# A change to a kernel

A Trainium2 kernel in Tile. Each change is traced through the code before it is run; then its result is given, and at the end why.

## The inputs

From the reference program:

~~~python
kernel_name = 'mk_adj_preln_d2_adj_128_641b36'
def setup_inputs(seed: int = 0):
    np.random.seed(seed)
    _w = jnp.asarray
    def _rec_inputs():
        import jax
        import jax.numpy as jnp
        _gk = jax.random.key(seed)
        x = -0.003407 + 1.001 * jax.random.normal(jax.random.fold_in(_gk, 1), (3327, 128), jnp.float32)
        _a = jax.random.bernoulli(jax.random.fold_in(_gk, 2), 0.00961827, (3327, 3327))
        _a = jnp.logical_or(_a, jnp.swapaxes(_a, -1, -2))
        _a = jnp.logical_or(_a, jnp.eye(3327, dtype=bool))
        _af = _a.astype(jnp.float32)
        _af = _af * jax.random.uniform(jax.random.fold_in(_gk, 3), (3327, 3327), jnp.float32, 0.05, 1)
        adj = _af
        return x, adj
    x, adj = _rec_inputs()
    def _L0_gnn_setup():
        import jax, jax.numpy as jnp
        import numpy as np
        N = 1024
        IN_DIM = 128
        OUT_DIM = 128
        HEADS = 4
        def _gatv2_head(x, A_shape, w1, w2, a, Wlin):
            x1 = x @ w1
            x2 = x @ w2
            E = jax.nn.leaky_relu(x1[:, None, :] + x2[None, :, :], negative_slope=0.01)
            s = E @ a
            s = jnp.tanh(s / 8.0) * 8.0
            s = jnp.exp(s) * A_shape
            s = s / jnp.sum(s, axis=-1, keepdims=True)
            out = s @ x @ Wlin.T
            return jax.nn.leaky_relu(out, negative_slope=0.01)
        key = jax.random.key(seed)
        ks = jax.random.split(key, 7)
        x = jax.random.normal(ks[0], (N, IN_DIM), dtype=jnp.float32)
        A_shape = jax.random.uniform(ks[1], (N, N), dtype=jnp.float32)
        w1 = jax.random.normal(ks[2], (HEADS, IN_DIM, OUT_DIM), dtype=jnp.float32)
        w2 = jax.random.normal(ks[3], (HEADS, IN_DIM, OUT_DIM), dtype=jnp.float32)
        a = jax.random.normal(ks[4], (HEADS, OUT_DIM), dtype=jnp.float32)
        Wlin = jax.random.normal(ks[5], (HEADS, OUT_DIM, IN_DIM), dtype=jnp.float32) * (1.0 / np.sqrt(IN_DIM))
        w = jax.random.normal(ks[6], (OUT_DIM * HEADS, OUT_DIM), dtype=jnp.float32)
        return {'x': x, 'A_shape': A_shape, 'w1': w1, 'w2': w2, 'a': a, 'Wlin': Wlin, 'w': w}
    _L0_gnn_all = _L0_gnn_setup()
    _L0_gnn_in = {k: v for k, v in _L0_gnn_all.items() if k in ('w1', 'w2', 'a', 'Wlin', 'w', )}
    del _L0_gnn_all
    def _L1_gnn_setup():
        import jax, jax.numpy as jnp
        import numpy as np
        N = 8192
        IN_DIM = 128
        OUT_DIM = 128
        EDGE_P = 0.002
        key = jax.random.key(seed)
        k1, k2, k3, k4 = jax.random.split(key, 4)
        H = jax.random.normal(k1, (N, IN_DIM), dtype=jnp.float32)
        A = (jax.random.uniform(k2, (N, N)) < EDGE_P).astype(jnp.float32)
        limit = np.sqrt(6.0 / (IN_DIM + OUT_DIM)).astype(np.float32)
        W = jax.random.uniform(k3, (OUT_DIM, IN_DIM), minval=-limit, maxval=limit, dtype=jnp.float32)
        bound = 1.0 / np.sqrt(IN_DIM)
        b = jax.random.uniform(k4, (OUT_DIM,), minval=-bound, maxval=bound, dtype=jnp.float32)
        return {'H': H, 'A': A, 'W': W, 'b': b}
    _L1_gnn_all = _L1_gnn_setup()
    _L1_gnn_in = {k: v for k, v in _L1_gnn_all.items() if k in ('W', 'b', )}
    del _L1_gnn_all
    return {
        "x": x,
        "adj": adj,
        "L0_gnn_w1": _L0_gnn_in["w1"],
        "L0_gnn_w2": _L0_gnn_in["w2"],
        "L0_gnn_a": _L0_gnn_in["a"],
        "L0_gnn_Wlin": _L0_gnn_in["Wlin"],
        "L0_gnn_w": _L0_gnn_in["w"],
        "L1_gnn_W": _L1_gnn_in["W"],
        "L1_gnn_b": _L1_gnn_in["b"],
    }
~~~

## The kernel

This version passes the check below. Parts that the changes do not touch are left out, as marked.

~~~python
from contextlib import ExitStack
import concourse.bass as bass
import concourse.tile as tile
from concourse import mybir
from concourse.bass import ds
from concourse.masks import make_identity
from concourse._compat import with_exitstack
F32 = mybir.dt.float32
AF = mybir.ActivationFunctionType
OP = mybir.AluOpType
AX = mybir.AxisListType
PSUM = bass.MemoryType.PSUM
P = 128
SLOPE = 0.01
CAP = 8.0
EPS = 1e-5
BANK = 512
# ... lines 18 to 28 left out
def _norm_relu(nc, pool, out, x):
# ... lines 30 to 36 left out
    sq = pool.tile(big, F32, name="ln_sq")
# ... lines 38 to 41 left out
    nc.vector.tensor_scalar(var, sqs, 1.0 / d, EPS, op0=OP.mult, op1=OP.add)
    rstd = pool.tile([P, nb], F32, name="ln_rstd")
    _inv_sqrt(nc, pool, rstd, var)
    nc.vector.scalar_tensor_tensor(out, out, 0.0, rstd[:, :, None].to_broadcast(big), op0=OP.max, op1=OP.mult)
SLOTS = 32
# ... lines 47 to 54 stand in the diff
    H = w1.shape[0]
    NB = NP // P
    BIG = [P, NB, D]
    parts, at = [], 0
    while at < NP:
# ... lines 60 to 66 left out
    with ExitStack() as l0:
        res = l0.enter_context(tc.tile_pool(name="d_res", bufs=1))
        h_sb = res.tile(BIG, F32, name="d_h")
        hT = res.tile([P, NP], F32, name="d_hT")
# ... lines 71 to 76 left out
        sel = res.tile([P, H, 63], F32, name="d_sel")
        nc.scalar.dma_start(w1_sb, w1.rearrange("h k d -> k h d"))
        nc.scalar.dma_start(w_sb, w.rearrange("(h k) d -> k h d", k=P))
        with tc.tile_pool(name="d_pre", bufs=1) as pre, tc.tile_pool(
            name="d_pre_ps", bufs=4, space=PSUM
        ) as pre_ps:
            w2_sb = pre.tile([P, H, D], F32, name="d_w2")
# ... lines 84 to 99 left out
            for b0 in range(0, NB, 4):
# ... lines 101 to 105 left out
                for h in range(H):
                    px = pre_ps.tile([P, BANK], F32, name="d_pre_x")
# ... lines 108 to 114 left out
        ps_tr = l0.enter_context(tc.tile_pool(name="d_ps_tr", bufs=1, space=PSUM))
        ps_acc = l0.enter_context(tc.tile_pool(name="d_ps_acc", bufs=1, space=PSUM))
        x_flat = x_sb.rearrange("p b d -> p (b d)")
        with tc.For_i(0, NB, 1) as ib:
# ... lines 119 to 133 left out
            for h in range(H):
                s = spool.tile([P, NP], F32, name="d_s")
                for c0, width in parts:
# ... lines 137 to 140 left out
                    for m in range(32):
                        rs = []
# ... lines 143 to 180 left out
                po = ps_tr.tile([P, 4, P], F32, name="d_tr")
# ... lines 182 to 193 left out
def _sparse_layers(tc, nc, x, adj, w1, w2, a, wlin, w, gw, gb_sb, gwT, x_sb, dinv, flag, ident, out):
    NP, D = x.shape
    H = w1.shape[0]
    NB = NP // P
    BIG = [P, NB, D]
# ... lines 199 to 209 stand in the diff
        AT_d = dram.tile([NS * NP, 4 * P], F32, name="AT_d")
        w1_sb = res.tile([P, H, D], F32, name="w1_sb")
        w2_sb = res.tile([P, H, D], F32, name="w2_sb")
        wlinT = res.tile([P, H, D], F32, name="wlinT")
        w_sb = res.tile([P, H, D], F32, name="w_sb")
# ... lines 215 to 221 stand in the diff
        qmask = res.tile([P, 8], F32, name="qmask")
        hoff = res.tile([P, 2], F32, name="hoff")
        ones = res.tile([P, P], F32, name="ones")
        lower = res.tile([P, P], F32, name="lower")
        rowid = res.tile([P, 1], F32, name="rowid")
# ... lines 227 to 241 left out
        nc.gpsimd.affine_select(qmask, qmask, [[16, 8]], OP.is_ge, 0.0, base=15, channel_multiplier=-1)
        nc.gpsimd.affine_select(lower, ones, [[1, P]], OP.is_gt, 0.0, base=0, channel_multiplier=-1)
        nc.gpsimd.affine_select(lower[:, HALF:], lower[:, HALF:], [[0, HALF]], OP.is_ge, 0.0, base=-HALF, channel_multiplier=1)
        pa = l0.enter_context(tc.tile_pool(name="pa", bufs=1))
        pb = l0.enter_context(tc.tile_pool(name="pb", bufs=2))
        pat = l0.enter_context(tc.tile_pool(name="pat", bufs=2))
# ... lines 248 to 260 stand in the diff
            nc.vector.tensor_scalar(yi, vi, 1, None, op0=OP.arith_shift_right)
            nc.vector.tensor_scalar(yi, yi, -1.0, float(0x5F3759DF), op0=OP.mult, op1=OP.add)
            yield
            q = pb.tile([P, n], F32, name="q")
# ... lines 265 to 269 left out
        def load(b):
            blks[b].adjb = pa.tile([P, NP], F32, name="adjb")
            nc.sync.dma_start(blks[b].adjb, adj[b * P:(b + 1) * P, :])
        def prep(b, k):
            adjb = blks[b].adjb
            hTb = pb.tile([P, P], F32, name="hTb")
            nc.sync.dma_start(hTb, hT_d[:, b * P:(b + 1) * P])
            csum = pb.tile([P, 4], F32, name="csum")
# ... lines 278 to 286 stand in the diff
                for q in range(n):
# ... lines 288 to 297 stand in the diff
            codes = None
            part = NP // 4
            for sgm in range(64):
                if sgm % 32 == 0:
                    codes = pa.tile([P, 2, part], mybir.dt.uint16, name="codes")
                    for i in range(2):
                        c0 = (sgm // 16 + i) * part
# ... lines 305 to 313 left out
                    tab_at += 4
            while tab_at < NB:
# ... lines 316 to 321 stand in the diff
            nc.vector.tensor_scalar(dv[:, :1], deg, 1.0, None, op0=OP.add)
            nc.vector.tensor_scalar(dv[:, 1:2], dv[:, :1], 0.0, None, op0=OP.is_gt)
            nc.vector.tensor_scalar(dv[:, 2:], dv[:, 1:2], -1.0, 1.0, op0=OP.mult, op1=OP.add)
            nc.vector.scalar_tensor_tensor(dv[:, :1], dv[:, :1], 0.0, dv[:, 2:], op0=OP.max, op1=OP.add)
# ... lines 326 to 335 left out
            lq = pb.tile([P, 4, 8, 16], F32, name="lq", bufs=1)
            nc.vector.tensor_tensor(lq, modsel.rearrange("p (q s) -> p q s", q=8)[:, None].to_broadcast([P, 4, 8, 16]),
# ... lines 338 to 350 stand in the diff
            for r in range(EXTRA // 8):
                top = lists[:, 64 + 8 * r:64 + 8 * r + 8]
# ... lines 353 to 358 left out
            some = pb.tile([P, EXTRA], F32, name="some")
            cnt = pb.tile([P, 1], F32, name="cnt")
            nc.vector.tensor_scalar(some, ext[:, :EXTRA], 0.0, None, op0=OP.is_gt, op1=OP.add, accum_out=cnt)
            nc.vector.tensor_copy(ext[:, 41:42], rowid)
            nc.vector.tensor_copy(ext[:, 42:42 + H], p_all[:, b, H:])
# ... lines 364 to 370 stand in the diff
            nc.vector.tensor_add(end, cnt, ext[:, 40:41])
            yield
            lsum = pb.tile([P, 1], F32, name="lsum")
            nc.vector.tensor_reduce(lsum, lists[:, :64 + EXTRA], AX.X, OP.add)
            miss = pb.tile([P, 1], F32, name="miss")
# ... lines 376 to 381 left out
            oi = pb.tile([P, 2 * OVT * P], F32, name="oi")
            nc.vector.tensor_scalar(oi, iota_e, ext[:, 40:41], None, op0=OP.is_ge)
            yield
            nc.vector.scalar_tensor_tensor(oi, iota_e, end, oi, op0=OP.is_lt, op1=OP.mult)
# ... lines 386 to 392 stand in the diff
            ex = pb.tile([P, 2 * OVT, 48], F32, name="ex")
            nc.scalar.copy(ex, ex_ps)
            yield
            rel = pb.tile([P, 2 * OVT], F32, name="rel")
            nc.vector.tensor_sub(rel, epos, ex[:, :, 40])
            big = [P, 2 * OVT, EXTRA]
            hit = pb.tile(big, F32, name="lq", bufs=1)
            nc.vector.tensor_tensor(hit, rel[:, :, None].to_broadcast(big), iota_e[:, None, :EXTRA].to_broadcast(big), OP.is_equal)
            yield
            nc.vector.tensor_mul(hit, hit, ex[:, :, :EXTRA])
# ... lines 403 to 420 stand in the diff
            nc.scalar.activation(x1n, pm[:, :H * P].rearrange("p (h i) -> p h i", h=H), AF.Copy, scale=-1.0)
            pmx = pb.tile([P, 16, H], F32, name="pmx")
            nc.vector.tensor_tensor(pmx, tmask[:, :, None].to_broadcast([P, 16, H]),
# ... lines 424 to 532 stand in the diff
            nc.vector.tensor_tensor(agn, ag[:, :, :D], rec[:, :, None].to_broadcast([P, 2, D]), OP.mult)
            yield
            yield
            pt = ps_tr.tile([P, 4, P], F32, name="tr")
# ... lines 537 to 545 left out
            po = ps_tr.tile([P, 4, P], F32, name="tr")
# ... lines 547 to 555 left out
            py = ps_tr.tile([P, 4, P], F32, name="tr")
            for h in range(H):
                nc.tensor.matmul(py[:, 0, :], outT[:, h, :], w_sb[:, h, :], start=(h == 0), stop=(h == H - 1))
            xn = pv.tile([P, D], F32, name="xn")
            st = pb.tile([P, 3], F32, name="st")
            nc.vector.scalar_tensor_tensor(xn, x_sb[:, b, :], 1.0, py[:, 0, :], op0=OP.mult, op1=OP.add, accum_out=st[:, :1])
# ... lines 562 to 570 stand in the diff
            nc.vector.tensor_copy(st[:, 2:], k.dv[:, :1])
            yield
            rs = pb.tile([P, 2], F32, name="rs")
            yield from inv_root(rs, st[:, 1:])
            nc.vector.tensor_scalar(cen, cen, 0.0, rs[:, :1], op0=OP.max, op1=OP.mult)
# ... lines 576 to 579 left out
            pt = ps_tr.tile([P, 4, P], F32, name="tr")
# ... lines 581 to 584 left out
            ph1 = ps_tr.tile([P, 4, P], F32, name="tr")
            nc.tensor.matmul(ph1[:, 0, :], sq, gwT, start=True, stop=True)
            nc.vector.tensor_add(cen, ph1[:, 0, :], gb_sb)
            nc.vector.tensor_scalar(x_sb[:, b, :], cen, dinv[:, b:b + 1], None, op0=OP.mult)
            yield
# ... lines 590 to 604 stand in the diff
                    if next(preps[b], "end") == "end":
                        done[b] = NPREP
                    else:
# ... lines 608 to 633 stand in the diff
                hi = min(n, lo + 4)
                eng = nc.scalar if k % 2 else nc.sync
                eng.dma_start(v[:, lo:hi, :w], AT_d[s * NP + (j0 + lo) * P:s * NP + (j0 + hi) * P, :w].rearrange("(j p) i -> p j i", p=P))
# ... lines 637 to 645 stand in the diff
            yield
# ... lines 647 to 669 stand in the diff
                ending.append(strip_out(s, po))
            for e in ending:
# ... lines 672 to 677 stand in the diff
            nc.gpsimd.affine_select(rq3, ones[:, :1].to_broadcast([P, 8, 16]), [[-1, 8], [-8, 16]], OP.is_equal, 0.0,
                                    base=0, channel_multiplier=1)
            rq = pre.tile([P, 8], F32, name="rq")
            nc.vector.tensor_reduce(rq, rq3, AX.X, OP.add)
            nc.vector.tensor_copy(modsel.rearrange("p (q s) -> p q s", q=8), rq[:, :, None].to_broadcast([P, 8, 16]))
            wlin_sb = pre.tile([P, H, D], F32, name="wlin_sb")
            nc.scalar.dma_start(wlin_sb, wlin.rearrange("h o d -> o h d"))
            a_sb = pre.tile([H, D], F32, name="a_sb")
            nc.scalar.dma_start(a_sb, a)
            gw_sb = pre.tile([P, D], F32, name="gw_sb")
            nc.scalar.dma_start(gw_sb, gw)
# ... lines 689 to 699 stand in the diff
            nc.vector.tensor_copy(aT, pt[:, 1, :H])
            nc.vector.memset(sel, 0.0)
            nc.vector.tensor_scalar(sel[:, :, 31], aT, 1.0 - SLOPE, None, op0=OP.mult)
            wa = pre.tile([P, 3 * H], F32, name="wa")
            prod = pre.tile([P, H, D], F32, name="prod")
            nc.vector.tensor_mul(prod, w2_sb, a_bc)
            nc.vector.tensor_reduce(wa[:, :H], prod, AX.X, OP.add)
            nc.vector.tensor_mul(prod, w1_sb, a_bc)
# ... lines 708 to 715 stand in the diff
            nc.vector.tensor_scalar(tot, tot, 1.0 / D, None, op0=OP.mult)
            nc.vector.tensor_sub(cen, x_sb, tot[:, :, None].to_broadcast(BIG))
            sq = pre.tile(BIG, F32, name="sq")
            nc.scalar.activation(sq, cen, AF.Square)
            var = pre.tile([P, NB], F32, name="var")
            nc.vector.tensor_reduce(var, sq, AX.X, OP.add)
# ... lines 722 to 756 stand in the diff
            n = len(groups)
            for i in range(-1, n + 1):
                if i + 1 < n:
                    b, hb, m = groups[i + 1]
                    ht[i + 1] = stage_t(blks[b], hb, m)
                    slot()
                if 0 <= i < n:
                    b, hb, m = groups[i]
                    rs[i] = stage_z(blks[b], hb, m, ht.pop(i), slot)
# ... lines 766 to 777 stand in the diff
            for _ in lay:
                fetch()
def _dense_layer1(tc, nc, adj, gb_sb, gwT, x_sb, dinv, ident, out):
    NP = adj.shape[0]
    NB = NP // P
    D = gwT.shape[1]
    BIG = [P, NB, D]
    with ExitStack() as l1:
        res = l1.enter_context(tc.tile_pool(name="res1", bufs=1))
# ... lines 787 to 789 left out
        ps_o = l1.enter_context(tc.tile_pool(name="ps_o", bufs=2, space=PSUM))
# ... lines 791 to 793 left out
        for b0 in range(0, NB, 4):
            n = min(4, NB - b0)
            pt = ps_t.tile([P, 4, P], F32, name="pt")
# ... lines 797 to 800 left out
            for k in range(n):
                po = ps_o.tile([P, D], F32, name="po")
# ... lines 803 to 805 left out
        for ib in range(NB):
            adjb = apool.tile([P, NP], F32, name="adj1")
            nc.sync.dma_start(adjb, adj[ib * P:(ib + 1) * P, :])
            po = ps_o.tile([P, D], F32, name="po")
            for j0 in range(0, NB, 4):
                n = min(4, NB - j0)
                pt = ps_t.tile([P, 4, P], F32, name="pt")
# ... lines 813 to 842 left out
):
    nc = tc.nc
    NP, D = x.shape
    NB = NP // P
    BIG = [P, NB, D]
    const = ctx.enter_context(tc.tile_pool(name="const", bufs=1))
    ident = const.tile([P, P], F32, name="ident")
# ... lines 850 to 861 left out
    with tc.tile_pool(name="chk", bufs=1) as chk, tc.tile_pool(name="chk_ps", bufs=1, space=PSUM) as chk_ps:
# ... lines 863 to 872 left out
_N, _D = 3327, 128
_NPAD = 3328
def kernel(x, adj, L0_gnn_w1, L0_gnn_w2, L0_gnn_a, L0_gnn_Wlin, L0_gnn_w, L1_gnn_W, L1_gnn_b):
# ... lines 876 to 891 left out
    for name, v in given.items():
        v = _np.ascontiguousarray(v)
        arrays[f"in_{name}_dram"] = v
        args.append(nc.dram_tensor(f"in_{name}_dram", v.shape, mybir.dt.from_np(v.dtype), kind="ExternalInput").ap())
    args.append(nc.dram_tensor("out_0_dram", (_NPAD, _D), F32, kind="ExternalOutput").ap())
# ... lines 897 to 900 left out
~~~

## The check

Each version is built for the chip and then run in the instruction-level simulator with its race detector on. The run must end, and the outputs must be finite and agree with the reference within bounds. A version can fail by a data race, a semaphore race, a deadlock, NaN or inf, wrong values, a read of memory that it has not written, or a refusal by the build. The simulator fills memory that was never written with NaN and refuses most reads of bytes that still belong to an earlier tile. Tile gives a tile its slot at its first write; tiles of one tag take their slots in the order in which the code first writes them, while other ready work may be reordered; a deadlock over slots is found when the kernel is built.

## Change 1, to the kernel above

~~~diff
--- before.py
+++ after.py
@@ -47,8 +47,10 @@
 EXTRA = 40
 HALF = 64
 OVT = 3
-ROW = 198
+ROW = 720
+UNIT = 240
 FEAT = 64
+PROJ = 208
 WORK = 133
 def _dense_layer0(tc, nc, x, adj, w1, w2, a, wlin, w, x_sb, ident):
     NP, D = x.shape
@@ -199,11 +201,13 @@
     SEG = NP // 64
     NT = 32
     NG = 9
-    NTAB = 2
+    WT = 8
+    NW = NT // WT
+    LATE = 1
     with ExitStack() as l0:
         res = l0.enter_context(tc.tile_pool(name="res", bufs=1))
         dram = l0.enter_context(tc.tile_pool(name="dram", bufs=1, space=bass.MemoryType.DRAM))
-        tables = [dram.tile([2 * (NP + 1), ROW], F32, name=f"table{k}") for k in range(NTAB)]
+        tables = [dram.tile([NP + 1, ROW], F32, name=f"table{k}") for k in range(2)]
         hT_d = dram.tile([P, NP], F32, name="hT_d")
         xn_d = dram.tile([NP, D], F32, name="xn_d")
         NS = -(-NB // 4)
@@ -215,7 +219,7 @@
         sel = res.tile([P, H, 63], F32, name="sel")
         p_all = res.tile([P, NB, 2 * H], F32, name="p_all")
         code = res.tile([P, NP], mybir.dt.uint16, name="code")
-        iota_e = res.tile([P, 2 * OVT * P], F32, name="iota_e")
+        iota_e = res.tile([P, 2 * OVT * P], mybir.dt.uint16, name="iota_e")
         epos = res.tile([P, 2 * OVT], F32, name="epos")
         tmask = res.tile([P, 16], F32, name="tmask")
         modsel = res.tile([P, P], F32, name="modsel")
@@ -248,13 +252,15 @@
         ph = l0.enter_context(tc.tile_pool(name="ph", bufs=2))
         pr = l0.enter_context(tc.tile_pool(name="pr", bufs=2))
         pv = l0.enter_context(tc.tile_pool(name="pv", bufs=1))
+        pe_ = l0.enter_context(tc.tile_pool(name="pe", bufs=2))
         ps_tr = l0.enter_context(tc.tile_pool(name="ps_tr", bufs=2, space=PSUM))
-        ps_z = l0.enter_context(tc.tile_pool(name="ps_z", bufs=3, space=PSUM))
+        ps_z = l0.enter_context(tc.tile_pool(name="ps_z", bufs=2, space=PSUM))
         ps_s = l0.enter_context(tc.tile_pool(name="ps_s", bufs=1, space=PSUM))
-        ps_m = l0.enter_context(tc.tile_pool(name="ps_m", bufs=1, space=PSUM))
         ps_a = l0.enter_context(tc.tile_pool(name="ps_a", bufs=1, space=PSUM))
         class Blk:
             pass
+        def bank():
+            return ps_tr.tile([P, 4, P], F32, name="tr").rearrange("p a b -> p (a b)")
         def inv_root(y, v):
             n = v.shape[1]
             yi, vi = y.bitcast(mybir.dt.int32), v.bitcast(mybir.dt.int32)
@@ -278,9 +284,6 @@
             deg = pb.tile([P, 1], F32, name="deg")
             nc.scalar.activation(adjb, adjb, AF.Copy, accum_out=deg)
             yield
-            tab = tables[b % NTAB]
-            k.tab = tab
-            tab_v = [tab[t0:t0 + NP, :HALF].rearrange("(b p) c -> p b c", p=P) for t0 in (0, NP + 1)]
             def tables_step(j0):
                 n = min(4, NB - j0)
                 pt = ps_tr.tile([P, 4, P], F32, name="tr")
@@ -288,10 +291,8 @@
                     nc.tensor.transpose(pt[:, q, :], adjb[:, (j0 + q) * P:(j0 + q + 1) * P], ident)
                 at = pat.tile([P, 4, P], F32, name="at")
                 nc.scalar.copy(at[:, :n, :], pt[:, :n, :])
-                for hb in range(2):
-                    nc.sync.dma_start(tab_v[hb][:, j0:j0 + n, :], at[:, :n, HALF * hb:HALF * hb + HALF])
                 at0 = (b // 4) * NP
-                nc.sync.dma_start(AT_d[at0 + j0 * P:at0 + (j0 + n) * P, b % 4 * P:b % 4 * P + P].rearrange("(b p) c -> p b c", p=P),
+                nc.scalar.dma_start(AT_d[at0 + j0 * P:at0 + (j0 + n) * P, b % 4 * P:b % 4 * P + P].rearrange("(b p) c -> p b c", p=P),
                                   at[:, :n, :])
             cand = pb.tile([P, 2, 256], F32, name="cand", bufs=1)
             tab_at = 0
@@ -316,6 +317,7 @@
                 tables_step(tab_at)
                 tab_at += 4
                 yield
+            k.turned = True
             if b + 1 < NB:
                 load(b + 1)
             dv = pb.tile([P, 3], F32, name="dv", bufs=4)
@@ -338,13 +340,11 @@
                                     lists[:, :64].rearrange("p (c s) -> p c s", c=4)[:, :, None, :].to_broadcast([P, 4, 8, 16]), OP.mult)
             yield
             yield
-            pm = ps_m.tile([P, BANK], F32, name="pm")
+            pm = bank()
             for c in range(4):
                 nc.tensor.matmul(pm[:, 16 * c:16 * c + 16], lq[:, c].rearrange("p q s -> p (q s)"), tmask, start=True, stop=True)
-            idx = pb.tile([P, 2, 4, 8], mybir.dt.int32, name="idx")
-            for hb in range(2):
-                nc.vector.tensor_scalar(idx[:, hb], pm[:, :64].rearrange("p (c t) -> p c t", c=4)[:, :, 8 * hb:8 * hb + 8],
-                                        -1.0, float(NP + hb * (NP + 1)), op0=OP.mult, op1=OP.add)
+            idx = pb.tile([P, NW, 16], mybir.dt.int32, name="idx")
+            nc.vector.tensor_scalar(idx, pm[:, :64].rearrange("p (c t) -> p c t", c=4), -1.0, float(NP), op0=OP.mult, op1=OP.add)
             k.idx = idx
             yield
             flat = cand.rearrange("p a b -> p (a b)")
@@ -364,7 +364,7 @@
             nc.vector.memset(ext[:, 46:48], 0.0)
             yield
             yield
-            pm = ps_m.tile([P, BANK], F32, name="pm")
+            pm = bank()
             nc.tensor.matmul(pm[:, :1], lower, cnt, start=True, stop=True)
             nc.vector.tensor_add(ext[:, 40:41], pm[:, :1], hoff[:, :1])
             end = pb.tile([P, 1], F32, name="end")
@@ -386,7 +386,7 @@
             k.oi = oi
             yield
             yield
-            pm = ps_m.tile([P, BANK], F32, name="pm")
+            pm = bank()
             ex_ps = pm[:, :2 * OVT * 48].rearrange("p (t c) -> p t c", c=48)
             for t in range(2 * OVT):
                 nc.tensor.matmul(ex_ps[:, t, :], oi[:, t * P:(t + 1) * P], ext, start=True, stop=True)
@@ -403,18 +403,17 @@
             hits = pb.tile([P, 2 * OVT], F32, name="hits")
             nc.vector.tensor_reduce(hits, hit, AX.X, OP.add)
             idxo = pb.tile([P, 2, OVT], mybir.dt.int32, name="idxo")
-            for hb in range(2):
-                nc.vector.tensor_scalar(idxo[:, hb], hits[:, OVT * hb:OVT * hb + OVT], -1.0, float(NP + hb * (NP + 1)),
-                                        op0=OP.mult, op1=OP.add)
+            thirds = float(ROW // UNIT)
+            nc.vector.tensor_scalar(idxo.rearrange("p c t -> p (c t)"), hits, -thirds, thirds * NP, op0=OP.mult, op1=OP.add)
             k.idxo, k.ex = idxo, ex
             k.ready = True
             yield
-            pm = ps_m.tile([P, BANK], F32, name="pm")
+            pm = bank()
             nc.tensor.matmul(pm, hTb, w1_sb.rearrange("p h d -> p (h d)"), start=True, stop=True)
             x1b = pb.tile([P, H * D], F32, name="x1b")
             nc.scalar.copy(x1b, pm)
             yield
-            pm = ps_m.tile([P, BANK], F32, name="pm")
+            pm = bank()
             for h in range(H):
                 nc.tensor.matmul(pm[:, h * P:(h + 1) * P], w1_sb[:, h, :], hTb, start=True, stop=True)
             x1n = pb.tile([P, H, P], F32, name="x1n")
@@ -424,109 +423,130 @@
                                     p_all[:, b, None, :H].to_broadcast([P, 16, H]), OP.mult)
             yield
             yield
-            pm = ps_m.tile([P, BANK], F32, name="pm")
+            pm = bank()
             nc.tensor.matmul(pm[:, :16 * H], modsel, pmx.rearrange("p t h -> p (t h)"), start=True, stop=True)
             pex = pb.tile([P, 16, H], F32, name="pex")
             nc.scalar.copy(pex, pm[:, :16 * H].rearrange("p (t h) -> p t h", h=H))
             k.x1b, k.x1n, k.pex, k.hTb = x1b, x1n, pex, hTb
             yield
-        def gather(k, hb):
-            g = pg.tile([P, NT + OVT, ROW], F32, name="g")
-            for t in range(NT + OVT):
-                at = k.idx[:, hb, t // 8, t % 8:t % 8 + 1] if t < NT else k.idxo[:, hb, t - NT:t - NT + 1]
-                nc.gpsimd.indirect_dma_start(
-                    out=g[:, t, :], out_offset=None, in_=k.tab[:, :],
-                    in_offset=bass.IndirectOffsetOnAxis(ap=at, axis=0))
-            k.g[hb] = g
+        def gather(b, hb, w):
+            k = blks[b]
+            tab = tables[hb]
+            if w == NW:
+                g, n, at, tab = pe_.tile([P, OVT, UNIT], F32, name="ge"), OVT, k.idxo[:, hb], tab.rearrange("r (k u) -> (r k) u", u=UNIT)
+            else:
+                g, n, at = pg.tile([P, WT, ROW], F32, name="g"), WT, k.idx[:, w, WT * hb:WT * hb + WT]
+            for t in range(n):
+                nc.gpsimd.indirect_dma_start(out=g[:, t, :], out_offset=None, in_=tab[:, :],
+                                             in_offset=bass.IndirectOffsetOnAxis(ap=at[:, t:t + 1], axis=0))
+            k.g[hb, w] = g
+        def weights(b, hb):
+            assert blks[b].turned
+            c0 = b % 4 * P + HALF * hb
+            nc.sync.dma_start(tables[hb][:NP, :HALF].rearrange("(p r) c -> p r c", p=P),
+                              AT_d[b // 4 * NP:(b // 4 + 1) * NP, c0:c0 + HALF].rearrange("(p r) c -> p r c", p=P))
         def stage_t(k, hb, m):
-            nk = 4 if m < 8 else OVT
-            g = k.g[hb]
+            if m < 8:
+                return None
+            g = k.g[hb, NW]
             pt = ps_tr.tile([P, 4, P], F32, name="tr")
-            for q in range(nk):
-                nc.tensor.transpose(pt[:, q, :], g[:, m * 4 + q, FEAT:FEAT + D], ident)
-            hte = ph.tile([P, 4, P], F32, name="hte")
-            nc.scalar.copy(hte[:, :nk, :], pt[:, :nk, :])
+            for q in range(OVT):
+                nc.tensor.transpose(pt[:, q, :], g[:, q, FEAT:FEAT + D], ident)
+            hte = ph.tile([P, 4, P], F32, name="hte", bufs=1)
+            nc.scalar.copy(hte[:, :OVT, :], pt[:, :OVT, :])
             return hte
         def stage_z(k, hb, m, hte, slot):
             n = 4 * P if m < 8 else OVT * P
-            he = hte.rearrange("p a b -> p (a b)")[:, :n]
             out = []
-            for h in range(H):
-                z = ps_z.tile([P, BANK], F32, name="z")
-                r = pr.tile([P, BANK], F32, name=f"r{h}")
+            for hp in range(2):
+                z = ps_z.tile([P, 2, BANK], F32, name="z")
+                r = pr.tile([P, 2, BANK], F32, name=f"r{hp}")
+                for i in range(2):
+                    h = 2 * hp + i
+                    if m == 8:
+                        nc.tensor.matmul(z[:, i, :n], w2_sb[:, h, :], hte.rearrange("p a b -> p (a b)")[:, :n], start=True, stop=False)
+                        nc.tensor.matmul(z[:, i, :n], k.x1b[:, h * D:(h + 1) * D], k.oi[:, hb * n:(hb + 1) * n], start=False, stop=True)
+                    else:
+                        g = k.g[hb, m // 2]
+                        for q in range(4):
+                            nc.tensor.transpose(z[:, i, q * P:(q + 1) * P], g[:, m % 2 * 4 + q, PROJ + h * D:PROJ + (h + 1) * D], ident)
+                    if i == 0:
+                        slot()
                 if m == 8:
-                    nc.tensor.matmul(z[:, :n], w2_sb[:, h, :], he, start=True, stop=False)
-                    nc.tensor.matmul(z[:, :n], k.x1b[:, h * D:(h + 1) * D], k.oi[:, hb * n:(hb + 1) * n], start=False, stop=True)
-                    nc.scalar.activation(r[:, :n], z[:, :n], AF.Relu)
+                    nc.scalar.activation(r[:, :, :n], z[:, :, :n], AF.Relu)
                 else:
                     r0 = HALF * hb + 32 * (m % 2)
-                    nc.tensor.matmul(z[:, :n], w2_sb[:, h, :], he, start=True, stop=True)
-                    nc.vector.tensor_tensor(r.rearrange("p (i s) -> p i s", s=16), z.rearrange("p (i s) -> p i s", s=16),
-                                            k.x1n[:, h, r0:r0 + 32, None].to_broadcast([P, 32, 16]), OP.max)
+                    nc.vector.tensor_tensor(r.rearrange("p h (i s) -> p h i s", s=16), z.rearrange("p h (i s) -> p h i s", s=16),
+                                            k.x1n[:, 2 * hp:2 * hp + 2, r0:r0 + 32, None].to_broadcast([P, 2, 32, 16]), OP.max)
                 out.append(r)
                 slot()
             return out
         def stage_r(k, hb, m, rs):
             n = 4 * P if m < 8 else OVT * P
-            if m == 0:
+            at = m % 2
+            if at == 0:
                 k.s = ps_s.tile([P, BANK], F32, name="s")
             for h in range(H):
-                nc.tensor.matmul(k.s[32 * h:32 * h + 32, :n], sel[:, h, 31 - m:63 - m], rs[h][:, :n],
-                                 start=(m == 0), stop=(m == 8))
-        def finish(b, k, hb):
-            g = k.g[hb]
+                nc.tensor.matmul(k.s[32 * h:32 * h + 32, :n], sel[:, h, 31 - at:63 - at], rs[h // 2][:, h % 2, :n],
+                                 start=(at == 0), stop=(at == 1 or m == 8))
+        def finish(k, hb, w):
+            g, s = k.g.pop((hb, w)), k.s
+            nt, nk, nm = (WT, 4, 2) if w < NW else (OVT, OVT, 1)
             ssb = ph.tile([P, BANK], F32, name="ssb", bufs=1)
-            nc.scalar.copy(ssb, k.s)
+            nc.scalar.copy(ssb[:, :nk * P], s[:, :nk * P])
+            if w < NW:
+                wq = pb.tile([P, WT, 8], F32, name="wq")
+                diag = bass.AP(g.tensor, g.offset, [list(g.ap[0]), [ROW + 8, 8], [1, 8]])
+                nc.vector.tensor_tensor(wq, diag, qmask[:, None, :].to_broadcast([P, WT, 8]), OP.mult)
             yield
             yield
             pt = ps_tr.tile([P, 4, P], F32, name="tr")
-            for q in range(4):
+            for q in range(nk):
                 nc.tensor.transpose(pt[:, q, :], ssb[:, q * P:(q + 1) * P], ident)
-            sc = pb.tile([P, NT + OVT, H], F32, name="sc")
-            own = g[:, :, FEAT + D:FEAT + D + H]
-            pv4 = pt.rearrange("p k (h m) -> p m k h", m=32)
-            nc.vector.tensor_tensor(sc[:, :NT].rearrange("p (m k) h -> p m k h", k=4), pv4[:, :8],
-                                    own[:, :NT].rearrange("p (m k) h -> p m k h", k=4), OP.add)
-            nc.vector.tensor_tensor(sc[:, NT:], pv4[:, 8, :OVT], own[:, NT:], OP.add)
-            nc.vector.tensor_tensor(sc[:, :NT].rearrange("p (c t) h -> p c (t h)", c=4), sc[:, :NT].rearrange("p (c t) h -> p c (t h)", c=4),
-                                    k.pex[:, None, 8 * hb:8 * hb + 8].rearrange("p o t h -> p o (t h)").to_broadcast([P, 4, 8 * H]), OP.add)
-            nc.vector.tensor_add(sc[:, NT:], sc[:, NT:], k.ex[:, OVT * hb:OVT * hb + OVT, 42:42 + H])
-            yield
-            th = pb.tile([P, NT + OVT, H], F32, name="th")
-            nc.scalar.activation(th, sc, AF.Tanh, scale=1.0 / CAP)
-            pe = pb.tile([P, NT + OVT, H], F32, name="pe")
-            nc.scalar.activation(pe, th, AF.Exp, scale=CAP)
-            yield
-            wq = pb.tile([P, NT, 8], F32, name="wq", bufs=1)
-            diag = bass.AP(g.tensor, g.offset, [list(g.ap[0]), [8 * ROW, 4], [ROW + 8, 8], [1, 8]])
-            nc.vector.tensor_tensor(wq.rearrange("p (c t) q -> p c t q", c=4), diag,
-                                    qmask[:, None, None, :].to_broadcast([P, 4, 8, 8]), OP.mult)
-            yield
-            wt = pv.tile([P, NT, H, 8], F32, name="wt", bufs=2)
-            for t in range(0, NT, 16):
-                nc.vector.tensor_tensor(wt[:, t:t + 16], pe[:, t:t + 16, :, None].to_broadcast([P, 16, H, 8]),
-                                        wq[:, t:t + 16, None, :].to_broadcast([P, 16, H, 8]), OP.mult)
+            sc = pb.tile([P, WT, H], F32, name="sc")
+            nc.vector.tensor_tensor(sc[:, :nt].rearrange("p (m k) h -> p m k h", m=nm),
+                                    pt.rearrange("p k (h m) -> p m k h", m=32)[:, :nm, :nk],
+                                    g[:, :, FEAT + D:FEAT + D + H].rearrange("p (m k) h -> p m k h", m=nm), OP.add)
+            nc.vector.tensor_add(sc[:, :nt], sc[:, :nt], k.pex[:, 8 * hb:8 * hb + 8] if w < NW else
+                                 k.ex[:, OVT * hb:OVT * hb + OVT, 42:42 + H])
+            yield
+            th = pb.tile([P, WT, H], F32, name="th")
+            nc.scalar.activation(th[:, :nt], sc[:, :nt], AF.Tanh, scale=1.0 / CAP)
+            pe = pb.tile([P, WT, H], F32, name="pe")
+            nc.scalar.activation(pe[:, :nt], th[:, :nt], AF.Exp, scale=CAP)
+            yield
+            if w == 0:
+                k.ag = ps_a.tile([P, 2, 256], F32, name="ag")
+            ag = k.ag
+            if w < NW:
+                wt = pv.tile([P, WT, H, 8], F32, name="wt", bufs=2)
+                nc.vector.tensor_tensor(wt, pe[:, :, :, None].to_broadcast([P, WT, H, 8]),
+                                        wq[:, :, None, :].to_broadcast([P, WT, H, 8]), OP.mult)
                 yield
+                yield
+                for t in range(WT):
+                    u, cg = t // 4, t % 4
+                    nc.tensor.matmul(ag[32 * cg:32 * cg + 32, u, :WORK], wt[:, t].rearrange("p h q -> p (h q)"),
+                                     g[:, t, FEAT:FEAT + WORK], start=(w == 0 and t < 4), stop=False, skip_group_check=True)
+                allow("g")
+                return
             am = pb.tile([P, OVT, HALF], F32, name="am", bufs=1)
             wo = pv.tile([P, OVT, 8, H, 8], F32, name="wo")
             for t in range(OVT):
-                nc.vector.scalar_tensor_tensor(am[:, t, :], iota_e[:, :HALF], k.ex[:, OVT * hb + t, 41:42], g[:, NT + t, :HALF],
+                nc.vector.scalar_tensor_tensor(am[:, t, :], iota_e[:, :HALF], k.ex[:, OVT * hb + t, 41:42], g[:, t, :HALF],
                                                op0=OP.is_equal, op1=OP.mult)
-                nc.vector.tensor_tensor(wo[:, t], pe[:, NT + t, None, :, None].to_broadcast([P, 8, H, 8]),
+                nc.vector.tensor_tensor(wo[:, t], pe[:, t, None, :, None].to_broadcast([P, 8, H, 8]),
                                         am[:, t].rearrange("p (g q) -> p g q", q=8)[:, :, None, :].to_broadcast([P, 8, H, 8]), OP.mult)
                 yield
-            ag = ps_a.tile([P, 2, 256], F32, name="ag")
-            for t in range(NT):
-                c, u, cg = t // 8, (t // 4) % 2, t % 4
-                nc.tensor.matmul(ag[32 * cg:32 * cg + 32, u, :WORK], wt[:, t].rearrange("p h q -> p (h q)"),
-                                 g[:, t, FEAT:FEAT + WORK], start=(t < 4), stop=False, skip_group_check=True)
-                if t % 8 == 7:
-                    yield
+            yield
             for t in range(OVT):
                 for u in range(2):
                     nc.tensor.matmul(ag[:, u, :WORK], wo[:, t, 4 * u:4 * u + 4].rearrange("p g h q -> p (g h q)"),
-                                     g[:, NT + t, FEAT:FEAT + WORK], start=False, stop=(t == OVT - 1), skip_group_check=True)
-            allow()
+                                     g[:, t, FEAT:FEAT + WORK], start=False, stop=(t == OVT - 1), skip_group_check=True)
+            allow("ge")
+            tails.append(close(k, hb))
+        def close(k, hb):
+            ag, b = k.ag, k.b
             rec = pv.tile([P, 2], F32, name="rec")
             nc.vector.reciprocal(rec, ag[:, :, WORK - 1])
             agn = pv.tile([P, 2, D], F32, name="agn")
@@ -562,9 +582,9 @@
             nc.sync.dma_start(xn_d[b * P:(b + 1) * P, :], xn)
             yield
             nc.vector.tensor_scalar(st[:, :1], st[:, :1], -1.0 / D, None, op0=OP.mult)
-            cen = pv.tile([P, D], F32, name="cen1")
+            two = pv.tile([P, 2, D], F32, name="agn")
+            cen, sq = two[:, 0], two[:, 1]
             nc.vector.tensor_scalar(cen, xn, st[:, :1], None, op0=OP.add)
-            sq = pv.tile([P, D], F32, name="sq1")
             nc.vector.scalar_tensor_tensor(sq, cen, 1.0, cen, op0=OP.mult, op1=OP.mult, accum_out=st[:, 1:2])
             yield
             nc.vector.tensor_scalar(st[:, 1:2], st[:, 1:2], 1.0 / D, EPS, op0=OP.mult, op1=OP.add)
@@ -590,15 +610,15 @@
         blks = []
         for b in range(NB):
             k = Blk()
-            k.g, k.ready = {}, False
+            k.g, k.b, k.ready, k.turned = {}, b, False, False
             blks.append(k)
         NPREP = 59
         SLOTP = 6 * 2 * NG
         AHEAD = 0.5
         preps = [prep(b, blks[b]) for b in range(NB)]
         done = [0] * NB
-        state = {"slot": 0, "fetched": 0, "limit": 3}
-        ends = []
+        state = {"slot": 0, "fetched": 0, "g": 4, "ge": 2}
+        ends, tails = [], []
         def advance(upto):
             for b in range(NB):
                 while done[b] < NPREP and b * NPREP + done[b] < upto:
@@ -608,26 +628,34 @@
                         done[b] += 1
                         assert done[b] < NPREP
         def fetch():
-            while state["fetched"] < min(state["limit"], 2 * NB) and blks[state["fetched"] // 2].ready:
-                gather(blks[state["fetched"] // 2], state["fetched"] % 2)
+            while state["fetched"] < len(fetches):
+                b, hb, w = fetches[state["fetched"]]
+                kind = "ge" if w == NW else "g"
+                if state[kind] == 0 or (b < NB and not blks[b].ready):
+                    return
+                state[kind] -= 1
+                if b == NB:
+                    strip(*pieces[w])
+                else:
+                    gather(b, hb, w)
+                    if w == LATE and b + hb > 0 and b + hb < NB:
+                        weights(b + hb, 1 - hb)
                 state["fetched"] += 1
-            while 2 * NB <= state["fetched"] < min(state["limit"], 2 * NB + len(pieces)):
-                strip(*pieces[state["fetched"] - 2 * NB])
-                state["fetched"] += 1
-        def allow():
-            state["limit"] += 1
+        def allow(kind):
+            state[kind] += 1
         def slot():
             state["slot"] += 1
             t = state["slot"] / SLOTP
-            while ends and next(ends[0], "end") == "end":
-                ends.pop(0)
+            for todo in (tails, ends):
+                while todo and next(todo[0], "end") == "end":
+                    todo.pop(0)
             advance(NPREP * (1 + t + min(1.0, t) * AHEAD))
             fetch()
-        PIECE = 13
+        PIECE = 11
         pieces = [(s, j0, min(PIECE, NB - j0)) for s in range(NS) for j0 in range(0, NB, PIECE)]
         strips = {}
         def strip(s, j0, n):
-            g = pg.tile([P, NT + OVT, ROW], F32, name="g")
+            g = pg.tile([P, WT, ROW], F32, name="g")
             v = g.rearrange("p t c -> p (t c)")[:, :n * 4 * P].rearrange("p (j i) -> p j i", j=n)
             w = min(4, NB - 4 * s) * P
             for k, lo in enumerate(range(0, n, 4)):
@@ -637,9 +665,9 @@
             strips[s, j0] = v
         def strip_out(s, po):
             n = min(4, NB - 4 * s)
-            ot = ph.tile([P, 4, P], F32, name="hte")
+            ot = ph.tile([P, 4, P], F32, name="hte", bufs=1)
             nc.scalar.copy(ot[:, :n, :], po[:, :n * P].rearrange("p (b i) -> p b i", b=n))
-            xo = pr.tile([P, BANK], F32, name="r0").rearrange("p (b d) -> p b d", b=4)[:, :n]
+            xo = pr.tile([P, 2, BANK], F32, name="r0")[:, 0].rearrange("p (b d) -> p b d", b=4)[:, :n]
             rows = slice(4 * s * P, (4 * s + n) * P)
             nc.sync.dma_start(xo, xn_d[rows, :].rearrange("(b p) d -> p b d", p=P))
             yield
@@ -647,23 +675,25 @@
             pt = ps_tr.tile([P, 4, P], F32, name="tr")
             for k in range(n):
                 nc.tensor.transpose(pt[:, k, :], ot[:, k, :], ident)
-            t = pr.tile([P, BANK], F32, name="r1").rearrange("p (b d) -> p b d", b=4)[:, :n]
+            t = pr.tile([P, 2, BANK], F32, name="r1")[:, 0].rearrange("p (b d) -> p b d", b=4)[:, :n]
             nc.vector.tensor_add(t, pt[:, :n, :], x_sb[:, 4 * s:4 * s + n, :])
             nc.vector.tensor_tensor(t, t, dinv[:, 4 * s:4 * s + n, None].to_broadcast([P, n, D]), OP.mult)
             nc.vector.scalar_tensor_tensor(xo, t, 0.0, xo, op0=OP.max, op1=OP.add)
             nc.scalar.dma_start(out[rows, :].rearrange("(b p) d -> p b d", p=P), xo)
         def layer1():
-            ending = []
+            ending, used = [], 0
             for s in range(NS):
                 w = min(4, NB - 4 * s) * P
-                po = ps_z.tile([P, BANK], F32, name="z")
+                po = ps_z.tile([P, 2, BANK], F32, name="z")[:, 0]
                 for j in range(NB):
                     if j == NB - 1 and s == 0:
                         yield "all"
                     nc.tensor.matmul(po[:, :w], x_sb[:, j, :], strips[s, j - j % PIECE][:, j % PIECE, :w],
                                      start=(j == 0), stop=(j == NB - 1))
-                    if j % PIECE == PIECE - 1 or j == NB - 1:
-                        allow()
+                    used += j % PIECE == PIECE - 1 or j == NB - 1
+                    if s > 0 or j == NB - 1:
+                        state["g"] += used
+                        used = 0
                     while ending and next(ending[0], "end") == "end":
                         ending.pop(0)
                     yield "one"
@@ -672,6 +702,7 @@
                 for _ in e:
                     pass
         groups = [(b, hb, m) for b in range(NB) for hb in range(2) for m in range(NG)]
+        fetches = [(b, hb, w) for b in range(NB) for hb in range(2) for w in range(NW + 1)] + [(NB, 0, i) for i in range(len(pieces))]
         with tc.tile_pool(name="pre", bufs=1) as pre:
             load(0)
             rq3 = pre.tile([P, 8, 16], F32, name="rq3")
@@ -689,11 +720,11 @@
             a_bc = pre.tile([P, H, D], F32, name="a_bc")
             nc.scalar.dma_start(a_bc, a[None, :, :].to_broadcast([P, H, D]))
             aT = pre.tile([P, H], F32, name="aT")
-            pt = ps_z.tile([P, BANK], F32, name="z").rearrange("p (h i) -> p h i", h=H)
+            pt = ps_z.tile([P, 2, BANK], F32, name="z")[:, 0].rearrange("p (h i) -> p h i", h=H)
             for h in range(H):
                 nc.tensor.transpose(pt[:, h, :], wlin_sb[:, h, :], ident)
             nc.vector.tensor_copy(wlinT, pt)
-            pt = ps_z.tile([P, BANK], F32, name="z").rearrange("p (h i) -> p h i", h=H)
+            pt = ps_z.tile([P, 2, BANK], F32, name="z")[:, 0].rearrange("p (h i) -> p h i", h=H)
             nc.tensor.transpose(pt[:, 0, :], gw_sb, ident)
             nc.tensor.transpose(pt[:, 1, :H], a_sb, ident[:H, :H])
             nc.vector.tensor_copy(gwT, pt[:, 0, :])
@@ -708,8 +739,6 @@
             nc.vector.tensor_reduce(wa[:, H:2 * H], prod, AX.X, OP.add)
             nc.vector.tensor_scalar(wa[:, 2 * H:], wa[:, H:2 * H], SLOPE, None, op0=OP.mult)
             nc.vector.tensor_scalar(wa[:, :H], wa[:, :H], SLOPE, None, op0=OP.mult)
-            hq = pre.tile([P, NB, ROW - FEAT], F32, name="hq")
-            nc.vector.memset(hq[:, :, P:], 1.0)
             cen = pre.tile(BIG, F32, name="cen")
             tot = pre.tile([P, NB], F32, name="tot")
             nc.vector.tensor_reduce(tot, x_sb, AX.X, OP.add)
@@ -722,35 +751,40 @@
             nc.vector.tensor_scalar(var, var, 1.0 / D, EPS, op0=OP.mult, op1=OP.add)
             rstd = pre.tile([P, NB], F32, name="rstd")
             _inv_sqrt(nc, pre, rstd, var)
-            hT = pre.tile([P, NP], F32, name="hT")
             zero = pre.tile([1, ROW], F32, name="zero")
             nc.vector.memset(zero, 0.0)
-            tab = tables[0]
-            for t0 in (0, NP + 1):
-                nc.scalar.dma_start(tab[t0 + NP:t0 + NP + 1, :], zero)
+            for tab in tables:
+                nc.scalar.dma_start(tab[NP:NP + 1, :], zero)
             for b0 in range(0, NB, 4):
                 n = min(4, NB - b0)
-                own = hq[:, b0:b0 + n]
-                nc.vector.scalar_tensor_tensor(own[:, :, :P], cen[:, b0:b0 + n], 0.0,
+                img = pre.tile([P, 4, ROW - FEAT], F32, name="img", bufs=2)
+                nc.gpsimd.memset(img[:, :n, P + H:PROJ - FEAT], 1.0)
+                nc.vector.scalar_tensor_tensor(img[:, :n, :P], cen[:, b0:b0 + n], 0.0,
                                                rstd[:, b0:b0 + n, None].to_broadcast([P, n, D]), op0=OP.max, op1=OP.mult)
-                pt = ps_z.tile([P, BANK], F32, name="z").rearrange("p (h i) -> p h i", h=4)
+                pt = ps_z.tile([P, 2, BANK], F32, name="z")
                 for k in range(n):
-                    nc.tensor.transpose(pt[:, k, :], hq[:, b0 + k, :P], ident)
-                nc.scalar.copy(hT[:, b0 * P:(b0 + n) * P], pt[:, :n, :].rearrange("p a b -> p (a b)"))
-                px = ps_z.tile([P, BANK], F32, name="z")[:, :12 * H].rearrange("p (k c) -> p k c", k=4)
+                    nc.tensor.transpose(pt[:, 0, k * P:(k + 1) * P], img[:, k, :P], ident)
+                hT = pre.tile([P, BANK], F32, name="hT", bufs=2)
+                nc.scalar.copy(hT[:, :n * P], pt[:, 0, :n * P])
+                px = pt[:, 1, :12 * H].rearrange("p (k c) -> p k c", k=4)
                 for k in range(n):
-                    nc.tensor.matmul(px[:, k, :], hT[:, (b0 + k) * P:(b0 + k + 1) * P], wa, start=True, stop=True)
-                nc.vector.tensor_copy(own[:, :, P:P + H], px[:, :n, :H])
+                    nc.tensor.matmul(px[:, k, :], hT[:, k * P:(k + 1) * P], wa, start=True, stop=True)
+                nc.vector.tensor_copy(img[:, :n, P:P + H], px[:, :n, :H])
                 nc.scalar.copy(p_all[:, b0:b0 + n, :], px[:, :n, H:])
-                for t0 in (0, NP + 1):
-                    nc.sync.dma_start(tab[t0 + b0 * P:t0 + (b0 + n) * P, FEAT:].rearrange("(b p) c -> p b c", p=P), own)
-                nc.scalar.dma_start(hT_d[:, b0 * P:(b0 + n) * P], hT[:, b0 * P:(b0 + n) * P])
+                for k0 in range(0, n, 2):
+                    m = min(2, n - k0)
+                    pz = ps_z.tile([P, 2, BANK], F32, name="z")
+                    for k in range(m):
+                        nc.tensor.matmul(pz[:, k, :], hT[:, (k0 + k) * P:(k0 + k + 1) * P], w2_sb.rearrange("p h d -> p (h d)"),
+                                         start=True, stop=True)
+                    nc.scalar.copy(img[:, k0:k0 + m, PROJ - FEAT:], pz[:, :m, :])
+                for tab in tables:
+                    nc.sync.dma_start(tab[b0 * P:(b0 + n) * P, FEAT:].rearrange("(b p) c -> p b c", p=P), img[:, :n, :])
+                nc.scalar.dma_start(hT_d[:, b0 * P:(b0 + n) * P], hT[:, :n * P])
             advance(NPREP)
-            for t0 in (0, NP + 1):
-                to, of = [t[t0:t0 + NP, FEAT:].rearrange("(p r) c -> p r c", p=P) for t in (tables[1], tables[0])]
-                nc.sync.dma_start(to, of)
-                nc.scalar.dma_start(tables[1][t0 + NP:t0 + NP + 1, :], zero)
-        pg = l0.enter_context(tc.tile_pool(name="pg", bufs=3))
+            for hb in range(2):
+                weights(0, hb)
+        pg = l0.enter_context(tc.tile_pool(name="pg", bufs=4))
         with tc.manual_schedule():
             fetch()
             ht, rs = {}, {}
@@ -766,12 +800,12 @@
                 if 0 <= i - 1 < n:
                     b, hb, m = groups[i - 1]
                     stage_r(blks[b], hb, m, rs.pop(i - 1))
-                    if m == NG - 1:
-                        ends.append(finish(b, blks[b], hb))
+                    if m % 2 or m == NG - 1:
+                        ends.append(finish(blks[b], hb, m // 2))
                     slot()
             lay = layer1()
             todo = "one"
-            while ends:
+            while ends or tails:
                 slot()
                 if todo == "one":
                     todo = next(lay)
~~~

### Trace

1. The hunks, in order.
- `ROW` becomes 720. `UNIT` 240 and `PROJ` 208 are new.
- There are two tables `[NP+1, ROW]`, one per half `hb`, in place of two per-block tables with stacked halves. `iota_e` becomes uint16.
- Pool `pe` is added with bufs 2. `ps_z` goes from 3 to 2 bufs, `ps_m` goes away, and `bank()` draws tag `tr`.
- `prep` drops its table writes, moves the `AT_d` store to the scalar queue and sets `k.turned`. `idx` is `[P,4,16]`, and `idxo` is scaled by 3.
- `gather` works per window. `weights` copies `AT_d` columns into a table.
- `stage_t`, `stage_z` and `stage_r` use projected rows and two-bank `z`. `finish` runs per window, and `close` goes to `tails`.
- `fetch` has two credits, `g` 4 and `ge` 2. `PIECE` is 11, and layer 1 returns credits late.
- The preamble builds `img` with projections. `pg` has 4 bufs.

2. PSUM. `tr` has 2 banks. `z` is `[P,2,512]` fp32, 2 banks times 2 slots = 4. `s` is 1 and `ag` is 2*256*4 = 2048 bytes, 1. The sum is 8. Each matmul or transpose stays in one bank, because `z[:, i, ...]` picks the bank.

3. SBUF once `pg` is open, in bytes per partition.
- Growth: `g` from 3*27720 = 83160 to 4*23040 = 92160 (+9000); `ge` 2*2880 = +5760.
- Savings: `iota_e` 1536, `hte` 2048, `wt` 6144, `cen1`/`sq1` 1024, `wq` 512, and `sc`/`th`/`pe` 3*2*432 = 2592, in all 13856.
- `r0`/`r1` at 4096*2 each equal the old four tags.
- Counted here and below without the padding of slots to 32 bytes, the net is +904. Left-out tiles keep the total from being formed, and the printed ones alone are already large, so a small risk stays.
- In the `pre` phase, `hq` and `hT` (27248) give way to `img` and `hT` (20992+4096), `zero` adds 2088, and the outer pools are 8096 smaller. That phase shrinks.

4. Row layout. Are all 720 columns written before a gather? `img` has 656 columns: 0..127 by the norm, 128..131 by `px`, 132..143 by the memset, 144..655 by `pz`. They land at table columns 64..719. `weights(0, hb)` fills 0..63 for both tables. Row NP comes from `zero`. The ones column `FEAT+WORK-1` = 196 is `img` column 132, set to 1.0. For the last `b0` = 24, n = 2 and one `pz` pair covers it. Every column has a writer.

5. Indices. `idx[:, w, 8*hb:8*hb+8]` matches the old c = w, t%8. For overflow, the table viewed as `(r k) u` has 3*3329 = 9987 rows. The largest index is 3*3328 = 9984, in bounds and exact in fp32. 240 columns cover 64..196.

6. Math of `z`. `pz` is hT.T @ w2, so row columns PROJ+h*D hold the projection. Transposing gives what `w2_sb[:, h, :]` times `he` gave. m = 5 reads window 2, tiles 4..7. The max against `x1n` has shape [P,2,32,16], three free dimensions, like the existing `lq` operation with [P,4,8,16]. The padding row gives z = 0 with weight 0.

7. Scores. For m%2 = 0 or 1, `sel[:, h, 31-at:63-at]` puts `a` on row `at` and zeros on the others. at = 0 starts the group, at = 1 ends it. At m = 8, start and stop are both set over 384 columns, and `ssb[:, :nk*P]` copies just those.

8. `finish` reads `k.s` only at its first `next`. Can a later window have replaced it? Six slots pass per group. With a push at count S, nexts run at S+1..S+7 (six yields, then the end). The next `s` is first written at S+6, after the copy at S+1. The tight case is w = 3 followed by w = 4, pushed just before slot S+7. That slot's loop pops w = 3 and starts w = 4 at once, and the next `s` comes at S+12. The right tile is read.

9. `ag` has one slot. `close` reads it into `rec` and `agn` before its first yield, about S+16. The next half's first write is at its window-0 seventh step, about S+25. The flags are `start=(w == 0 and t < 4)`, one per quadrant. As the Trainium skill's PSUM page describes, that clears the bank's bits in the quadrant, so u = 1 at t = 4..7 overwrites and later windows add. No second start falls in the group.

10. Credits and `g` slots. The first `fetch` takes windows 0..3 and the overflow of (0,0). (0,1,0) follows `allow("g")` after the last reader of window 0, and overflow uses `ge`. Slot reuse always waits on earlier instructions in program order, so no cycle appears.

11. Table reuse. (b,0,1) triggers `weights(b,1)`, and the last gathers from table 1 were (b-1,1,4), earlier. (b,1,1) triggers `weights(b+1,0)`, after (b,0,4). Both use tracked DRAM tiles, and the transfer is ordered behind the gathers by Tile, not by queue. Columns 0..63 are all it writes. The sync queue may stall there, but only on earlier work.

12. Does `assert blks[b].turned` hold at its first hard case, `weights(1,0)`? Window 1's push is at count 29, with `allow` at slot 36. upto = 59*(1+36/108*1.5) = 88.5, so prep 1 has taken 30 steps. `turned` must be set within them. The yields of the segment loop are left out. Printed yields after `turned` number 16, with more inside the top-8 loop, so `turned` may fall near step 30. It cannot be decided here. For b ≥ 1 about 49 steps are done, so only the first block is tight.

13. `bank()` shares two slots. Every printed `pm` is written and read with no yield between, as are `py` and `ph1`. The parts of `close` around `pt` and `po` are partly left out.

14. Double-buffered operands. Block 0's `ex` is last read near slot 120. Prep 2 reaches its `ex` in step 43, t = 0.5+42/59 = 1.21, slot 131. `oi` is read by about 106 and replaced near 126. Both old reads are issued first.

15. `wq`'s diagonal: offset t*(ROW+8)+q stays inside 8*720. uint16 `iota_e` holds 0..767, and VectorE converts it to fp32. Its writer is left out.

16. Layer 1. A piece is 11*512 = 5632 of 5760 elements. Four credits fetch pieces 0..3, and s = 0 needs 0..2. At j = 25 three credits return and pieces 4..6 follow. j = 25 waits for "all", so block 25's `close` has written `x_sb`. The loop condition `ends or tails` keeps those tails alive.

17. Weighing. No certain fault shows. What remains is a builder-side stop: the `turned` assertion, or 904 bytes too many. The riskiest new access is `weights` overwriting a table still being gathered. It is closed by `if w == LATE and b + hb > 0 and b + hb < NB`, which places it after the other half's last gather, with Tile's tracking. The forecast is a pass.

Verdict before the run: it passes the check (chance of passing: 73 in 100).

### Result

The version deadlocked.

~~~text
DeadlockException: Deadlock detected!
Tile g_32974 (needed by I-32976, InstDMACopy from kernel.py::664) is waiting for a slot of tag 'g' (without tag= or offset=, a tile's tag is its name) of pool 'pg' (bufs=4); all of that tag's slots are held by g_32860, g_32864, g_32968, g_32970.
If the tiles on a line above must be live at the same time, raise bufs= for their tag or give some of them another tag.
  line 931, in kernel: with _tile.TileContext(nc) as tc:
~~~

## Trying a fix

`g_32974` finds the four `g` slots held by `g_32860`, `g_32864`, `g_32968` and `g_32970`. Pieces of 11, 11 and 4 blocks take 3, 3 and 1 copies, so the number gaps fit (1,0), (1,11), (1,22), (2,0) and, waiting, (2,11). `fetches` stores piece number i as w, and `kind = "ge" if w == NW else "g"` charges i = 4, piece (1,11), to `ge` although `strip` takes a `g` slot. Five pieces are thus issued on four credits. After strip 0 its three credits bring (1,22), (2,0) and (2,11), but only two slots come free. (2,11) waits for strip 1 to read (1,0). The scalar queue halts at I-32976; strip 0's output copy, likely needed by TensorE before j = 10, stands behind it. Only overflow gathers may be charged to `ge`.

~~~diff
--- before.py
+++ after.py
@@ -631,5 +631,5 @@
             while state["fetched"] < len(fetches):
                 b, hb, w = fetches[state["fetched"]]
-                kind = "ge" if w == NW else "g"
+                kind = "ge" if w == NW and b < NB else "g"
                 if state[kind] == 0 or (b < NB and not blks[b].ready):
                     return
~~~

Every piece now costs a `g` credit. Four are out before strip 0 ends; its three credits bring (1,11), (1,22) and (2,0) into slots whose readers are already issued, and later pieces follow one credit each. No copy then waits for a later matmul. No tile or byte is added. The build stopped before any simulation, so a race or wrong values from the rest of the change could still show; a pass is more likely. Chance of passing: 80 in 100.

The patched version passed the check.

The run confirms that charging every piece to `g` ends the deadlock, and that values and races pass in the simulator; it was not run on a chip. It does not test the reading of the holders, which rests on the number gaps. The output copy's order needs no "likely", because its lines are printed: `fetch()` places the three pieces after the yield at j = 25 of strip 0, `strip_out` places its scalar copy at j = 0 of strip 1, and TensorE's transposes of that copy come at j = 2, ahead of the matmul at j = 10 that last reads (1,0). That `manual_schedule` keeps each queue in this order is inferred from its name and the message; its code is not printed. The patch cures the fault for the check. It gives up only the early copy of piece (1,11). A distinct kind field in `fetches` would serve too.

## Why change 1 failed

The deciding rule is that the instructions which release a slot must not themselves wait for the first write that wants it, nor for work queued behind that write. Placing them before that write, as the credits here are meant to do, is enough if all that they wait for, directly or not, is placed before it too. These credits keep that order only if each `g` tile costs one `g` credit. Before the change, gathers and pieces shared one `limit` and each took one `g` tile, so no piece number could select another credit.

On a chip. The build stops while the instructions are being ordered, so no program exists and nothing reaches a chip.

The trace in hindsight. Step 16 went wrong at "three credits return and pieces 4..6 follow". Its "Four credits fetch pieces 0..3" is true, but piece 4 needs no returned `g` credit, so the three credits bring pieces 5 to 7. Substituting the entries `(NB, 0, i)` into `kind = "ge" if w == NW else "g"` for i = 0 to 20 would have shown that i = 4 alone differs, while `strip` names its tile `g`.

Step 10 made the same omission. It checked credits only for gathers, then concluded "Slot reuse always waits on earlier instructions in program order, so no cycle appears". That holds only if each `g` allocation spends a `g` credit.

Step 17 therefore named the wrong risk. The `turned` assertion left open in step 12 did not stop the build, which got as far as the strips. The 904 bytes in step 3 add up correctly, and the patched version has the same tiles.

To carry over. Where one credit loop serves several kinds of work through a shared tuple, evaluate the credit choice for every entry, the tail kind included, and compare it with the tag that the called function really allocates. A field that means a window in one kind and a piece number in another needs its coinciding value tried by hand.
